# A change to a kernel

A Trainium2 kernel in Tile. Each change is traced through the code before it is run; then its result is given, and at the end why.

## The inputs

From the reference program:

~~~python
kernel_name = 'mk_conv_preact_d4_conv_nhwc96_26d54a'
~~~

The reference program's inputs, by name, type and shape:

~~~text
x: float32 [8, 48, 48, 96]
L0_conv_in_proj_w: float32 [384, 96]
L0_conv_conv_w: float32 [192, 1, 3, 3]
L0_conv_conv_b: float32 [192]
L0_conv_x_proj_weight: float32 [4, 38, 192]
L0_conv_dt_projs_weight: float32 [4, 192, 6]
L0_conv_dt_projs_bias: float32 [4, 192]
L0_conv_A_logs: float32 [768, 16]
L0_conv_Ds: float32 [768]
L0_conv_out_norm_w: float32 [192]
L0_conv_out_norm_b: float32 [192]
L0_conv_out_proj_w: float32 [96, 192]
L1_conv_in_proj_w: float32 [384, 96]
L1_conv_conv_w: float32 [192, 1, 3, 3]
L1_conv_conv_b: float32 [192]
L1_conv_x_proj_w: float32 [4, 48, 192]
L1_conv_dt_proj_w: float32 [4, 192, 16]
L1_conv_dt_proj_b: float32 [4, 192]
L1_conv_A_logs: float32 [768, 16]
L1_conv_Ds: float32 [768]
L1_conv_ln_gamma: float32 [192]
L1_conv_ln_beta: float32 [192]
L1_conv_out_proj_w: float32 [96, 192]
L2_conv_in_proj_w: float32 [384, 96]
L2_conv_conv_w: float32 [192, 1, 3, 3]
L2_conv_conv_b: float32 [192]
L2_conv_x_proj_w: float32 [4, 38, 192]
L2_conv_dt_proj_w: float32 [4, 192, 6]
L2_conv_dt_proj_b: float32 [4, 192]
L2_conv_A_logs: float32 [768, 16]
L2_conv_Ds: float32 [768]
L2_conv_out_norm_g: float32 [192]
L2_conv_out_norm_b: float32 [192]
L2_conv_out_proj_w: float32 [96, 192]
L3_conv_in_proj_w: float32 [96, 384]
L3_conv_conv_w: float32 [192, 1, 3, 3]
L3_conv_conv_b: float32 [192]
L3_conv_x_proj_w: float32 [192, 38]
L3_conv_dt_proj_w: float32 [6, 192]
L3_conv_dt_proj_b: float32 [192]
L3_conv_A_log: float32 [192, 16]
L3_conv_D_skip: float32 [192]
L3_conv_out_proj_w: float32 [192, 96]
L3_conv_ln_g: float32 [192]
L3_conv_ln_b: float32 [192]
~~~

## The kernel

This version passes the check below. Parts that the changes do not touch are left out, as marked.

~~~python
from contextlib import ExitStack
import concourse.bass as bass
import concourse.tile as tile
from concourse import mybir
from concourse._compat import with_exitstack
F32 = mybir.dt.float32
BF16 = mybir.dt.bfloat16
AF = mybir.ActivationFunctionType
ALU = mybir.AluOpType
ENGINES = (
    mybir.EngineType.PE, mybir.EngineType.DVE, mybir.EngineType.Activation,
    mybir.EngineType.Pool, mybir.EngineType.SP,
)
P = 128
NB, H, W, DM = 8, 48, 48, 96
L = H * W
DIN = 192
NS = 16
NLAYER = 4
# ... lines 20 to 26 left out
EDGE = 4 * W
QUAD = 4
ROWS = 10
CHUNKS = [(r * W, min(ROWS, H - r) * W) for r in range(0, H, ROWS)]
NCH = len(CHUNKS)
BANK = 512
SCAN = 16 * W
SCANS = [(s, min(SCAN, L - s)) for s in range(0, L, SCAN)]
EROWS = 3
ECHUNKS = [(r * W, min(EROWS, H - r) * W) for r in range(0, H, EROWS)]
C_CONVW, C_CONVB, C_DTB, C_ALOG, C_D, C_G, C_B = 0, 9, 10, 14, 78, 82, 83
# ... lines 38 to 41 left out
    o, at = {}, 0
# ... lines 43 to 53 left out
def ss2d_layers_kernel(ctx: ExitStack, tc: tile.TileContext, x_in, consts, weights, out):
    nc = tc.nc
    cpool = ctx.enter_context(tc.tile_pool(name="const", bufs=1))
    wpool = ctx.enter_context(tc.tile_pool(name="w", bufs=2))
    dpool = ctx.enter_context(tc.tile_pool(name="diag", bufs=1))
    upool = ctx.enter_context(tc.tile_pool(name="u", bufs=4))
    ddpool = ctx.enter_context(tc.tile_pool(name="dd", bufs=2))
    ypool = ctx.enter_context(tc.tile_pool(name="y", bufs=1))
    rpool = ctx.enter_context(tc.tile_pool(name="brow", bufs=2))
    cbpool = ctx.enter_context(tc.tile_pool(name="cb", bufs=9))
    bbpool = ctx.enter_context(tc.tile_pool(name="bb", bufs=3))
    apool = ctx.enter_context(tc.tile_pool(name="da", bufs=5))
    capool = ctx.enter_context(tc.tile_pool(name="carry", bufs=2))
    tmp = ctx.enter_context(tc.tile_pool(name="tmp", bufs=3))
    sm1 = ctx.enter_context(tc.tile_pool(name="sm1", bufs=1))
    sm2 = ctx.enter_context(tc.tile_pool(name="sm2", bufs=2))
    dram = ctx.enter_context(tc.tile_pool(name="dram", bufs=2, space=bass.MemoryType.DRAM))
    pacc = ctx.enter_context(tc.tile_pool(name="pacc", bufs=1, space=bass.MemoryType.PSUM))
    pb = ctx.enter_context(tc.tile_pool(name="pb", bufs=2, space=bass.MemoryType.PSUM))
    psum = ctx.enter_context(tc.tile_pool(name="psum", bufs=2, space=bass.MemoryType.PSUM))
# ... lines 74 to 76 left out
    ident = cst[:, 0:P]
    mean_w = cst[:, P : 2 * P]
    group_w = cst[0:DM, 2 * P : 2 * P + DM]
# ... lines 80 to 83 left out
    ln_eps = cpool.tile([P, 1], F32, name="ln_eps")
# ... lines 85 to 90 left out
    PARTS = 3
# ... lines 92 to 95 left out
    for b in range(2):
# ... lines 97 to 102 left out
        nc.vector.tensor_copy(
            pick2[:, :, 64 * b : 64 * b + 64],
            sel[: 2 * NR, b, :].unsqueeze(2).to_broadcast([2 * NR, NS, 64]),
        )
    nc.vector.tensor_copy(pick, sel[:NR, 0, :])
    mine = cpool.tile([P, 2], F32, name="mine")
# ... lines 109 to 117 stand in the diff
            self.rank = r = RANKS[l]
            self.nx = nx(r)
            cols, n = weight_columns(r)
            wt = wpool.tile([P, n], F32, name=f"w_{l}", tag="w")
            nc.sync.dma_start(wt, weights[l])
            part = {k: wt[:, a:b] for k, (a, b) in cols.items()}
            self.inw = part["inw"][0:DM]
            self.xp = part["xp"].rearrange("p (t f m) -> p t f m", t=2, f=2)
            self.dtw = part["dtw"].rearrange("p (k d) -> p k d", k=4)
            self.outw = part["outw"].rearrange("p (t c) -> p t c", t=2)
            self.par = part["par"].rearrange("p (t c) -> p t c", t=2)
            self.diag = None
        def derive(self):
# ... lines 131 to 144 stand in the diff
                mybir.AxisListType.X, ALU.max,
            )
            self.dsum = wpool.tile([P, 2], F32, name=f"dsum_{l}", tag="dsum")
# ... lines 148 to 158 stand in the diff
        def column(self, t, c):
            return self.par[:, int(t == 2), c : c + 1]
    layers = {}
    xs = {}
    state = {}
# ... lines 164 to 167 left out
    def silu(o, i, **kw):
        with tc.issue_after(nc.scalar.activation(o, i, AF.Silu, **kw).ins):
            nc.scalar.preload_act_table_set("natural_log_exp_and_others")
    def bank():
        return psum.tile([P, BANK], F32, name="ps", tag="ps")
# ... lines 173 to 183 stand in the diff
        def padded(name):
            pad = tmp.tile([P, H + 2, W + 2], F32, name=name, tag="tmp")
            nc.gpsimd.memset(pad[:, 0 : H + 2 : H + 1, :], 0.0)
            nc.gpsimd.memset(pad[:, 1 : H + 1, 0 : W + 2 : W + 1], 0.0)
# ... lines 188 to 194 stand in the diff
                ps = bank()
                for j in range(9):
                    dy, dx = divmod(j, 3)
                    nc.tensor.matmul(
                        ps[:, :m],
                        ly.diag[:, int(t == 2), j, :],
                        pad[:, r0 + dy : r0 + dy + nr, dx : dx + W],
# ... lines 202 to 242 stand in the diff
            yield from ly.derive()
        pad2 = padded(f"pad2_{l}_{p}")
# ... lines 245 to 266 stand in the diff
                nc.sync.dma_start(x, src[b])
            for _ in range(4):
                yield
            st = sm1.tile([DM, NCH, 6], F32, name="st", tag="st")
            for i, (c0, m) in enumerate(CHUNKS):
                nc.vector.bn_stats(st[:, i, :], x[:, c0 : c0 + m])
                if i % 2 == 1:
                    yield
            mv = sm1.tile([DM, 2], F32, name="mv", tag="mv")
# ... lines 276 to 298 stand in the diff
            q0 = 64 * b
            for c0, m in CHUNKS:
                r0, nr = c0 // W, m // W
                rows = slice(1 + r0, 1 + r0 + nr)
                ps = bank()
# ... lines 304 to 310 stand in the diff
                ps = bank()
# ... lines 312 to 318 stand in the diff
                )
# ... lines 320 to 379 stand in the diff
        c.dts = sm2.tile([64, SCAN], F32, name="dts", tag="dts")
        for b in c.batches:
            q0 = 32 * b if c.t == 2 else 0
# ... lines 383 to 386 left out
    def prepare(c):
        l, p, t, ph, d = c.l, c.p, c.t, c.ph, c.d
        ly, s = layers[l], state[l, p]
# ... lines 390 to 443 left out
    def pieces(m):
        return [(z, min(BANK, m - z)) for z in range(0, m, BANK)]
    def columns_of(l, t, ph, d, n):
        k = ph + 2 * d
        return layers[l].a[:, int(t == 2), k * NS + n : k * NS + n + 1]
    def picked(t, n):
# ... lines 450 to 459 stand in the diff
    class Chunk:
        def __init__(self, l, p, t, ph, d, i, group):
            self.l, self.p, self.t, self.ph, self.d, self.group = l, p, t, ph, d, group
            self.c0, self.m = SCANS[i if d == 0 else len(SCANS) - 1 - i]
            self.first, self.last = i == 0, i == len(SCANS) - 1
            self.batches = range(2) if t == 2 else (t,)
            self.brow = self.acc = self.dts = None
            self.cb, self.da, self.rq, self.b = {}, {}, {}, {}
# ... lines 468 to 495 left out
        def load(self, n):
            s, m, at = state[self.l, self.p], self.m, slice(self.c0, self.c0 + self.m)
            if n == 0:
                self.brow = rpool.tile([2 * NR, SCAN], BF16, name="brow", tag="brow")
# ... lines 500 to 506 stand in the diff
            for b in self.batches:
                o = cb[64 * b : 64 * b + 64] if self.t == 2 else cb
                rows = s["xd"][self.ph, b, row : row + 1, at]
                nc.sync.dma_start(
                    o[:, :m], rows.to_broadcast([64 if self.t == 2 else P, m])
                )
# ... lines 513 to 534 left out
        def scan(self, n):
            m = self.m
            way = (lambda z: z) if self.d == 0 else (lambda z: z[:, ::-1])
            carries = self.group["carry"]
            start = 0.0 if self.first else carries[:, n : n + 1]
            da, c = self.da.pop(n), self.cb[n][:, :m]
# ... lines 541 to 547 stand in the diff
            else:
                h = self.rq.pop(n)
                nc.vector.tensor_mul(b, h, b)
                nc.vector.tensor_tensor_scan(
                    way(h), ones.to_broadcast([P, m]), way(b), start, ALU.mult, ALU.add
                )
                nc.gpsimd.tensor_mul(c, c, da)
            nc.gpsimd.tensor_mul(c, c, h)
# ... lines 556 to 595 stand in the diff
            self.c0, self.m = 0 if d == 0 else L - EDGE, EDGE
            self.at = slice(self.c0, self.c0 + EDGE)
            self.first, self.last = ph == d == 0, ph == d == 1
            self.batches = range(2) if t == 2 else (t,)
            self.brow = self.acc = self.dts = None
            self.cb, self.da, self.rq, self.b = {}, {}, {}, {}
# ... lines 602 to 618 left out
        def load(self, i):
            s = state[self.l, self.p]
            if i == 0:
                self.brow = rpool.tile([2 * NR, SCAN], BF16, name="brow", tag="brow")
# ... lines 623 to 629 stand in the diff
            self.cb[i] = cb = self.quad(cb)
            for b in self.batches:
                o = cb[64 * b : 64 * b + 64] if self.t == 2 else cb
                rows = s["xd"][self.ph, b, row : row + QUAD, self.at]
                nc.sync.dma_start(
                    o, rows.unsqueeze(0).to_broadcast([64 if self.t == 2 else P, QUAD, EDGE])
                )
        def decay(self, i):
            self.da[i] = da = self.quad(apool.tile([P, SCAN], F32, name="da", tag="da"))
            for j in range(QUAD):
                nc.scalar.activation(
                    da[:, j, :], self.dl, AF.Exp,
                    scale=columns_of(self.l, self.t, self.ph, self.d, QUAD * i + j),
                )
        def spread(self, i):
# ... lines 645 to 648 left out
            self.b[i] = b = self.quad(b, 2 * BANK // QUAD)
            for j in range(QUAD):
                k, w = picked(self.t, QUAD * i + j)
                nc.tensor.matmul(b[:, j, :], w, self.brow[:k, :EDGE], start=True, stop=True)
        def scan(self, i):
# ... lines 654 to 660 stand in the diff
                    way(h[:, j, :]), ones.to_broadcast([P, EDGE]), way(b[:, j, :]), 0.0,
                    ALU.mult, ALU.add,
                )
            nc.gpsimd.tensor_mul(c, c, self.da.pop(i))
            nc.gpsimd.tensor_mul(c, c, h)
        def add_up(self, i):
            if i == 0:
                self.acc = pacc.tile([P, 2 * BANK], F32, name="acc", tag="acc")
            c = self.cb.pop(i)
            for j in range(QUAD):
                nc.tensor.matmul(
                    self.acc[:, :EDGE], ident, c[:, j, :],
# ... lines 673 to 679 stand in the diff
                s["y", t] = ypool.tile([P, L], F32, name=f"y_{l}_{p}_{t}", tag="y")
                nc.scalar.activation(
                    s["y", t], s["u"][t], AF.Copy,
                    scale=layers[l].dsum[:, int(t == 2) : int(t == 2) + 1],
                )
            y, acc = s["y", t], self.acc[:, :EDGE]
            if self.ph == 0:
                v = y[:, self.at]
            else:
                w0 = self.at.start // H
                v = y.rearrange("p (h w) -> p w h", w=W)[:, w0 : w0 + EDGE // H, :]
                acc = acc.rearrange("p (w h) -> p w h", h=H)
            nc.vector.tensor_add(v, v, acc)
            if self.last:
                if t == 0:
                    s["yd"] = dram.tile([3, P, L], F32, name=f"yd_{l}_{p}", tag="yd")
                nc.sync.dma_start(s["yd"][t], y)
    def epilogue(l, p):
        ly, s = layers[l], state[l, p]
        gn, yd, src = s["gn"], s["yd"], x_store(l, p)
        dst = x_store(l + 1, p) if l + 1 < NLAYER else None
# ... lines 701 to 714 stand in the diff
        loaded = {}
        def load(i):
            at = slice(ECHUNKS[i][0], sum(ECHUNKS[i]))
            x = sm2.tile([DM, 2, EM], F32, name="ex", tag="ex")
            nc.sync.dma_start(x, src[:, :, at].rearrange("b c m -> c b m"))
            y = sm2.tile([P, 3, EM], F32, name="ey", tag="ey")
            nc.sync.dma_start(y, yd[:, :, at].rearrange("t p m -> p t m"))
            loaded[i] = x, y
        load(0)
        for _ in range(3):
            yield
        for i, (c0, m) in enumerate(ECHUNKS):
# ... lines 727 to 755 stand in the diff
                nc.scalar.activation(
                    yc[:, ts, :], yc[:, ts, :], AF.Identity,
                    bias=ly.column(t, C_B), scale=ly.column(t, C_G),
# ... lines 759 to 764 left out
            for b in range(2):
                nc.tensor.matmul(
                    ps[half(b), 2, :], ly.inw[:, DIN + P : 2 * DIN], xn[:, b, :],
                    start=True, stop=True,
# ... lines 769 to 812 stand in the diff
    def keep_order(a, b):
        last = {}
        info = mybir.DependencyInfo(mybir.DependencyClass.NoSync, mybir.DependencyReason.DATA)
        for i in tc._region_blocks()[0].instructions[a:b]:
            if i.engine in ENGINES:
                if i.engine in last:
                    tc.add_manual_dep(i, last[i.engine], info, reason="order")
                last[i.engine] = i.name
    groups = [(t, ph, d) for t in range(3) for ph in range(2) for d in range(2)]
    LAG = 4
    LOADS, DECAYS = 3, 2
    def run(pairs, short):
# ... lines 825 to 837 left out
        def begin(l, p):
            if l not in layers:
                layers[l] = Layer(l)
            return prologue(l, p, l in short)
        todo = list(units())
        def get_ready(k):
# ... lines 844 to 850 left out
            if k < len(todo):
                (l, p, _), c, n = todo[k]
                if n == 0 and c.first and l not in short:
                    c.group["carry"] = capool.tile([P, NS], F32, name="carry", tag="carry")
                c.spread(n)
            early(DECAYS, "weigh")
            for i in range(k + DECAYS if k else 1, min(k + DECAYS + 1, len(todo))):
                todo[i][1].decay(todo[i][2])
# ... lines 859 to 865 stand in the diff
        for k, ((l, p, unit), c, n) in enumerate(todo):
            at = pairs.index((l, p))
            following = pairs[at + 1] if at + 1 < len(pairs) else None
            if l in short and unit == 0:
                mark()
            per = NS // QUAD if l in short else NS
# ... lines 872 to 885 stand in the diff
                drain(coming)
            if n == 10 and coming_to + 1 < len(chunks):
# ... lines 888 to 893 stand in the diff
            if k >= LAG:
                (bl, bp, _), b, bn = todo[k - LAG]
                b.add_up(bn)
# ... lines 897 to 905 stand in the diff
            catch_up()
        drain(epilogue(*pairs[-1]))
    last = NLAYER - 1
    run([(l, p) for l in range(NLAYER) for p in range(NPAIR)], (last,))
    keep_order(*marks[:2])
    every = sm1.tile([P, 1], F32, name="every", tag="every")
    nc.vector.tensor_reduce(every, faded, mybir.AxisListType.X, ALU.min)
    ps = bank()
# ... lines 914 to 916 left out
    with tc.If(nc.values_load(again, min_val=0, max_val=1) > 0):
# ... lines 918 to 931 left out
    inw, cw, cb, xp, dtw, dtb, alog, ds, g, b, outw = (
        np.asarray(inputs[pre + n], dtype=np.float32) for n in names
    )
    r = RANKS[l]
    if l == 3:
        inw, outw = inw.T, outw.T
        xp = np.stack([xp.T] * 4)
# ... lines 939 to 946 left out
        for ph in range(2)
    ]
    par = np.concatenate(
        [
            cw.reshape(DIN, 9),
            cb.reshape(DIN, 1),
            dtb.T,
            alog.transpose(1, 0, 2).reshape(DIN, 4 * NS),
# ... lines 955 to 960 left out
    cols, n = weight_columns(r)
# ... lines 962 to 985 left out
    args = {
        n: nc.dram_tensor(n, a.shape, mybir.dt.from_np(a.dtype), kind="ExternalInput").ap()
        for n, a in arrays.items()
    }
# ... lines 990 to 997 left out
~~~

## The check

Each version is built for the chip and then run in the instruction-level simulator with its race detector on. The run must end, and the outputs must be finite and agree with the reference within bounds. A version can fail by a data race, a semaphore race, a deadlock, NaN or inf, wrong values, a read of memory that it has not written, or a refusal by the build. The simulator fills memory that was never written with NaN and refuses most reads of bytes that still belong to an earlier tile. Tile gives a tile its slot at its first write; tiles of one tag take their slots in the order in which the code first writes them, while other ready work may be reordered; a deadlock over slots is found when the kernel is built.

## Change 1, to the kernel above

~~~diff
--- before.py
+++ after.py
@@ -109,9 +109,19 @@
     nc.vector.tensor_reduce(
         mine, ident.rearrange("p (b q) -> p b q", b=2), mybir.AxisListType.X, ALU.add
     )
-    mean_2 = cpool.tile([P, 2, P], F32, name="mean_2")
+    off = cpool.tile([P, P], F32, name="off")
+    nc.scalar.activation(off, mean_w, AF.Copy, scale=-1.0)
+    off_2 = cpool.tile([P, 2, P], F32, name="off_2")
+    off_22 = cpool.tile([P, P], F32, name="off_22")
     for b in range(2):
-        nc.vector.tensor_scalar_mul(mean_2[:, b, :], mean_w, mine[:, b : b + 1])
+        nc.scalar.activation(off_2[:, b, :], off, AF.Copy, scale=mine[:, b : b + 1])
+        nc.scalar.copy(off_22[:, 64 * b : 64 * b + 64], off_2[:, b, 0:64])
+    centre = cpool.tile([P, P], F32, name="centre")
+    nc.vector.tensor_add(centre, ident, off)
+    centre_22 = cpool.tile([P, P], F32, name="centre_22")
+    nc.vector.tensor_add(centre_22, ident, off_22)
+    minus_group = cpool.tile([DM, DM], F32, name="minus_group")
+    nc.scalar.activation(minus_group, group_w, AF.Copy, scale=-1.0)
     class Layer:
         def __init__(self, l):
             self.l = l
@@ -131,14 +141,14 @@
             l = self.l
             self.outw_2 = wpool.tile([P, 2, DM], F32, name=f"outw2_{l}", tag="outw2")
             for b in range(2):
-                nc.vector.tensor_scalar_mul(
-                    self.outw_2[:, b, :], self.outw[:, 1, :], mine[:, b : b + 1]
+                nc.scalar.activation(
+                    self.outw_2[:, b, :], self.outw[:, 1, :], AF.Copy, scale=mine[:, b : b + 1]
                 )
             yield
             self.a = wpool.tile([P, 2, 4 * NS], F32, name=f"a_{l}", tag="a")
             nc.scalar.activation(self.a, self.par[:, :, C_ALOG : C_ALOG + 4 * NS], AF.Exp)
-            yield
-            nc.vector.tensor_scalar_mul(self.a, self.a, -1.0)
+            nc.scalar.activation(self.a, self.a, AF.Copy, scale=-1.0)
+            yield
             self.amax = wpool.tile([P, 2, 4], F32, name=f"amax_{l}", tag="amax")
             nc.vector.tensor_reduce(
                 self.amax, self.a.rearrange("p t (k n) -> p t k n", n=NS),
@@ -148,11 +158,18 @@
             nc.vector.tensor_reduce(
                 self.dsum, self.par[:, :, C_D : C_D + 4], mybir.AxisListType.X, ALU.add
             )
+            yield
+            self.skip = dpool.tile([P, 2, P], F32, name=f"skip_{l}", tag="skip")
+            for t in range(2):
+                nc.scalar.activation(
+                    self.skip[:, t, :], ident, AF.Copy, scale=self.dsum[:, t : t + 1]
+                )
             self.diag = dpool.tile([P, 2, 9, P], F32, name=f"diag_{self.l}", tag="diag")
             for t in range(2):
                 for j in range(9):
-                    nc.vector.tensor_scalar_mul(
-                        self.diag[:, t, j, :], ident, self.par[:, t, C_CONVW + j : C_CONVW + j + 1]
+                    nc.scalar.activation(
+                        self.diag[:, t, j, :], ident, AF.Copy,
+                        scale=self.par[:, t, C_CONVW + j : C_CONVW + j + 1],
                     )
                     if j % 3 == 2:
                         yield
@@ -173,11 +190,12 @@
     def ends(z):
         return z.rearrange("... (a m) -> ... a m", m=EDGE)[..., 0 : L // EDGE : L // EDGE - 1, :]
     place = {"tiles": 3}
+    GATED = "gated"
     def prologue(l, p, short=False):
         ly = layers[l]
         gn = sm2.tile([DM, 2, 2], F32, name=f"gn_{l}_{p}", tag="gn")
         xd = dram.tile([2, 2, ly.nx, L], F32, name=f"xd_{l}_{p}", tag=f"xd{ly.rank}")
-        xb = dram.tile([2, 2, PARTS, 3 * NS, L], BF16, name=f"xb_{l}_{p}", tag="xb")
+        xb = dram.tile([2, 2, PARTS, 2, NS, L], BF16, name=f"xb_{l}_{p}", tag="xb")
         u = [None, None, None]
         state[l, p] = {"gn": gn, "xd": xd, "xb": xb, "u": u}
         src = x_store(l, p)
@@ -188,7 +206,7 @@
             return pad
         def convolve(pad, t):
             while place["tiles"] < t:
-                yield
+                yield GATED
             u[t] = upool.tile([P, L], F32, name=f"u_{l}_{p}_{t}", tag="u")
             for c0, m in CHUNKS:
                 r0, nr = c0 // W, m // W
@@ -202,41 +220,13 @@
                         start=(j == 0),
                         stop=(j == 8),
                     )
-                    if j % 2 == 0:
-                        yield
-                silu(u[t][:, c0 : c0 + m], ps[:, :m], bias=ly.column(t, C_CONVB))
-                yield
-        def split(xt, jobs):
-            rows = slice(2 * ly.rank, 2 * ly.rank + 3 * NS)
-            held, steps = {}, {}
-            def first(i, c0, m, to):
-                held[i] = parts, rest = (
-                    sm2.tile([ly.nx, PARTS, SCAN // 2], BF16, name="parts", tag="parts"),
-                    sm2.tile([ly.nx, SCAN // 2], F32, name="rest", tag="rest"),
-                )
-                nc.scalar.copy(parts[:, 0, :m], xt[:, c0 : c0 + m])
-            def second(i, c0, m, to):
-                parts, rest = held[i]
-                nc.gpsimd.tensor_sub(rest[:, :m], xt[:, c0 : c0 + m], parts[:, 0, :m])
-            def third(i, c0, m, to):
-                parts, rest = held[i]
-                nc.scalar.copy(parts[:, 1, :m], rest[:, :m])
-            def fourth(i, c0, m, to):
-                parts, rest = held[i]
-                nc.gpsimd.tensor_sub(parts[:, 2, :m], rest[:, :m], parts[:, 1, :m])
-            def store(i, c0, m, to):
-                parts, rest = held.pop(i)
-                for z, o in to:
-                    nc.sync.dma_start(
-                        o.rearrange("k n t -> n k t"), parts[rows, :, z : z + o.shape[-1]]
-                    )
-            for i, job in enumerate(jobs):
-                for at, part in ((0, first), (1, second), (4, third), (5, fourth), (7, store)):
-                    steps.setdefault(4 * i + at, []).append((part, (i, *job)))
-            for i in range(max(steps) + 1):
-                for part, args in steps.get(i, ()):
-                    part(*args)
-                yield
+                    yield True
+                nc.scalar.activation(
+                    u[t][:, c0 : c0 + m], ps[:, :m], AF.Identity, bias=ly.column(t, C_CONVB)
+                )
+            yield
+            silu(u[t], u[t])
+            yield
         if ly.diag is None:
             for _ in range(4):
                 yield
@@ -245,22 +235,32 @@
         for b in range(2):
             x = tmp.tile([DM, L], F32, name=f"x_{l}_{p}_{b}", tag="tmp")
             if l == 0:
-                for c0, m in CHUNKS:
-                    q = m // 4
-                    ld = sm1.tile([P, 4, DM], F32, name="ld", tag="ld")
+                loaded = []
+                def load(c0, m):
+                    ld = sm2.tile([P, 4, DM], F32, name="ld", tag="ld")
                     nc.sync.dma_start(
-                        ld[:q],
+                        ld[: m // 4],
                         x_in[2 * p + b, c0 : c0 + m, :].rearrange("(q j) c -> q j c", j=4),
                     )
+                    loaded.append(ld)
+                load(*CHUNKS[0])
+                load(*CHUNKS[1])
+                for _ in range(3):
+                    yield
+                for i, (c0, m) in enumerate(CHUNKS):
+                    q, ld = m // 4, loaded[i]
                     ps = bank()
                     for j in range(4):
                         nc.tensor.transpose(
                             ps[0:DM, j * q : (j + 1) * q], ld[:q, j, :], ident[:q, :q]
                         )
+                    yield True
                     nc.scalar.copy(
                         x[:, c0 : c0 + m].rearrange("c (q j) -> c j q", j=4),
                         ps[0:DM, :m].rearrange("c (j q) -> c j q", j=4),
                     )
+                    if i + 2 < NCH:
+                        load(*CHUNKS[i + 2])
                     yield
                 nc.sync.dma_start(src[b], x)
             else:
@@ -276,23 +276,21 @@
             nc.vector.bn_aggr(mv, st.rearrange("p a b -> p (a b)"))
             yield
             ps = bank()
-            nc.tensor.matmul(ps[0:DM, 0:1], group_w, mv[:, 0:1], start=True, stop=True)
-            yield
+            nc.tensor.matmul(ps[0:DM, 0:1], minus_group, mv[:, 0:1], start=True, stop=True)
+            yield True
             mg = sm1.tile([DM, 1], F32, name="mg", tag="mg")
-            nc.vector.tensor_copy(mg, ps[0:DM, 0:1])
+            nc.scalar.copy(mg, ps[0:DM, 0:1])
             dv = sm1.tile([DM, 1], F32, name="dv", tag="dv")
-            nc.vector.tensor_sub(dv, mv[:, 0:1], mg)
-            nc.vector.tensor_mul(dv, dv, dv)
-            nc.vector.tensor_add(dv, dv, mv[:, 1:2])
+            nc.scalar.activation(dv, mv[:, 0:1], AF.Square, bias=mg)
+            nc.scalar.activation(dv, dv, AF.Identity, bias=mv[:, 1:2])
             yield
             ps = bank()
             nc.tensor.matmul(ps[0:DM, 0:1], group_w, dv, start=True, stop=True)
-            yield
+            yield True
             scale, shift = gn[:, b, 0:1], gn[:, b, 1:2]
             nc.scalar.activation(scale, ps[0:DM, 0:1], AF.Ln, bias=gn_eps[0:DM])
             nc.scalar.activation(scale, scale, AF.Exp, scale=-0.5)
-            nc.vector.scalar_tensor_tensor(shift, mg, -1.0, scale, ALU.mult, ALU.mult)
-            yield
+            nc.scalar.activation(shift, mg, AF.Copy, scale=scale)
             nc.scalar.activation(x, x, AF.Identity, bias=shift, scale=scale)
             yield
             pad = padded(f"pad_{l}_{p}_{b}")
@@ -304,7 +302,7 @@
                 nc.tensor.matmul(
                     ps[:, :m], ly.inw[:, 0:P], x[:, c0 : c0 + m], start=True, stop=True
                 )
-                yield
+                yield True
                 nc.scalar.copy(
                     pad[:, rows, 1 : W + 1], ps[:, :m].rearrange("p (r w) -> p r w", w=W)
                 )
@@ -312,7 +310,7 @@
                 nc.tensor.matmul(
                     ps[q0 : q0 + 64, :m], ly.inw[:, P:DIN], x[:, c0 : c0 + m], start=True, stop=True
                 )
-                yield
+                yield True
                 nc.scalar.copy(
                     pad2[q0 : q0 + 64, rows, 1 : W + 1],
                     ps[q0 : q0 + 64, :m].rearrange("p (r w) -> p r w", w=W),
@@ -320,60 +318,106 @@
             yield
             yield from convolve(pad, b)
         yield from convolve(pad2, 2)
+        steps = {}
+        def later(i, held, f, *args):
+            steps.setdefault(i, []).append((held, f, args))
+        def parts_of(o, ph, b, src, dst, rows, m):
+            got = {}
+            def fetch():
+                got["raw"] = raw = sm1.tile([P, L // 4], F32, name="raw", tag="raw")
+                for d in range(2):
+                    nc.sync.dma_start(raw[rows * d : rows * d + rows, :m], src(d))
+            def first():
+                got["parts"] = parts = sm1.tile([P, PARTS, L // 4], BF16, name="parts", tag="parts")
+                nc.scalar.copy(parts[: 2 * rows, 0, :m], got["raw"][: 2 * rows, :m])
+            def second():
+                got["rest"] = rest = sm1.tile([P, L // 4], F32, name="rest", tag="rest")
+                at = slice(0, 2 * rows)
+                nc.gpsimd.tensor_sub(rest[at, :m], got["raw"][at, :m], got["parts"][at, 0, :m])
+            def third():
+                nc.scalar.copy(got["parts"][: 2 * rows, 1, :m], got["rest"][: 2 * rows, :m])
+            def fourth():
+                parts, at = got["parts"], slice(0, 2 * rows)
+                nc.gpsimd.tensor_sub(parts[at, 2, :m], got["rest"][at, :m], parts[at, 1, :m])
+            def store():
+                for d in range(2):
+                    nc.sync.dma_start(dst(d), got["parts"][rows * d : rows * d + rows, :, :m])
+            for i, f in ((0, fetch), (3, first), (4, second), (7, third), (8, fourth), (11, store)):
+                later(o + i, False, f)
+        def project(ps, ph, b, half, z, o):
+            q = slice(64 * b, 64 * b + 64)
+            w = ly.xp[:, 0, ph, :] if half == 0 else ly.xp[q, 1, ph, :]
+            z = z(u[b]) if half == 0 else z(u[2])[q]
+            nc.tensor.matmul(ps[: ly.nx, o], w, z, start=(half == 0), stop=(half == 1))
+        def x_projection(i, ph, b):
+            o, got = 12 * i, {}
+            def put(ps, c0, m):
+                if "xt" not in got:
+                    got["xt"] = tmp.tile([ly.nx, L], F32, name=f"xt_{l}_{p}_{ph}_{b}", tag="tmp")
+                xt, r0, nr = got["xt"], c0 // W, m // W
+                if ph == 0:
+                    nc.scalar.copy(xt[:, c0 : c0 + m], ps[: ly.nx, :m])
+                else:
+                    nc.scalar.copy(
+                        xt.rearrange("p (w h) -> p h w", h=H)[:, r0 : r0 + nr, :],
+                        ps[: ly.nx, :m].rearrange("p (r w) -> p r w", w=W),
+                    )
+            def mul(half, c0, m):
+                if half == 0:
+                    got["ps"] = bank()
+                project(got["ps"], ph, b, half, lambda z: z[:, c0 : c0 + m], slice(0, m))
+            for j, (c0, m) in enumerate(CHUNKS):
+                later(o + 2 * j, True, mul, 0, c0, m)
+                later(o + 2 * j + 1, True, mul, 1, c0, m)
+                later(o + 2 * j + 2, False, lambda *a: put(got["ps"], *a), c0, m)
+            later(o + 11, False, lambda: nc.sync.dma_start(xd[ph, b], got["xt"]))
+            row = 2 * ly.rank
+            parts_of(
+                o + 15, ph, b,
+                lambda d: xd[ph, b, row + 2 * NS * d : row + 2 * NS * d + NS, :].rearrange(
+                    "n (q m) -> (n q) m", q=4
+                ),
+                lambda d: xb[ph, b, :, d].rearrange("k n (q m) -> (n q) k m", q=4),
+                4 * NS, L // 4,
+            )
+        def x_projection_of_ends(i, ph, b):
+            o, got = 3 * i, {}
+            def mul():
+                got["ps"] = ps = bank()
+                for e in range(2):
+                    def end(z):
+                        if ph == 0:
+                            return z[:, e * (L - EDGE) : e * (L - EDGE) + EDGE]
+                        w0 = e * (W - EDGE // H)
+                        return z.rearrange("p (h w) -> p w h", w=W)[:, w0 : w0 + EDGE // H, :]
+                    for half in range(2):
+                        project(ps, ph, b, half, end, slice(e * EDGE, e * EDGE + EDGE))
+            def put():
+                xt = tmp.tile([ly.nx, 2 * EDGE], F32, name=f"xe_{l}_{p}_{ph}_{b}", tag="tmp")
+                nc.scalar.copy(xt, got["ps"][: ly.nx, : 2 * EDGE])
+                nc.sync.dma_start(
+                    ends(xd[ph, b]), xt.rearrange("n (e m) -> n e m", e=2)
+                )
+            later(o, True, mul)
+            later(o + 1, False, put)
+            row = 2 * ly.rank
+            def end(d):
+                return slice(0, EDGE) if d == 0 else slice(L - EDGE, L)
+            parts_of(
+                o + 5, ph, b,
+                lambda d: xd[ph, b, row + 2 * NS * d : row + 2 * NS * d + NS, end(d)],
+                lambda d: xb[ph, b, :, d, :, end(d)].rearrange("k n m -> n k m"),
+                NS, EDGE,
+            )
         for ph in range(2):
             for b in range(2):
-                q = slice(64 * b, 64 * b + 64)
-                if short:
-                    xt = tmp.tile([ly.nx, 2 * EDGE], F32, name=f"xe_{l}_{p}_{ph}_{b}", tag="tmp")
-                    ps = bank()
-                    for e in range(2):
-                        o = ps[: ly.nx, e * EDGE : (e + 1) * EDGE]
-                        for i, (w, z) in enumerate(
-                            ((ly.xp[:, 0, ph, :], u[b]), (ly.xp[q, 1, ph, :], u[2][q]))
-                        ):
-                            if ph == 0:
-                                z = z[:, e * (L - EDGE) : e * (L - EDGE) + EDGE]
-                            else:
-                                z = z.rearrange("p (h w) -> p w h", w=W)
-                                z = z[:, e * (W - EDGE // H) : e * (W - EDGE // H) + EDGE // H, :]
-                            nc.tensor.matmul(o, w, z, start=(i == 0), stop=(i == 1))
-                    yield
-                    nc.scalar.copy(xt, ps[: ly.nx, : 2 * EDGE])
-                    nc.sync.dma_start(
-                        ends(xd[ph, b]), xt.rearrange("n (e m) -> n e m", e=2)
-                    )
-                    yield
-                    yield from split(xt, [(0, 2 * EDGE, [
-                        (e * EDGE, xb[ph, b, :, :, e * (L - EDGE) : e * (L - EDGE) + EDGE])
-                        for e in range(2)
-                    ])])
-                    continue
-                xt = tmp.tile([ly.nx, L], F32, name=f"xt_{l}_{p}_{ph}_{b}", tag="tmp")
-                for c0, m in CHUNKS:
-                    r0, nr = c0 // W, m // W
-                    ps = bank()
-                    nc.tensor.matmul(
-                        ps[: ly.nx, :m], ly.xp[:, 0, ph, :], u[b][:, c0 : c0 + m],
-                        start=True, stop=False,
-                    )
-                    nc.tensor.matmul(
-                        ps[: ly.nx, :m], ly.xp[q, 1, ph, :], u[2][q, c0 : c0 + m],
-                        start=False, stop=True,
-                    )
-                    yield
-                    if ph == 0:
-                        nc.scalar.copy(xt[:, c0 : c0 + m], ps[: ly.nx, :m])
-                    else:
-                        nc.scalar.copy(
-                            xt.rearrange("p (w h) -> p h w", h=H)[:, r0 : r0 + nr, :],
-                            ps[: ly.nx, :m].rearrange("p (r w) -> p r w", w=W),
-                        )
-                yield
-                nc.sync.dma_start(xd[ph, b], xt)
-                yield from split(xt, [
-                    (z, SCAN // 2, [(0, xb[ph, b, :, :, z : z + SCAN // 2])])
-                    for z in range(0, L, SCAN // 2)
-                ])
+                (x_projection_of_ends if short else x_projection)(2 * ph + b, ph, b)
+        for i in range(max(steps) + 1):
+            held = False
+            for holds, f, args in steps.get(i, ()):
+                f(*args)
+                held = held or holds
+            yield held
     HALF = SCAN // 2
     def load_dt(c):
         r = layers[c.l].rank
@@ -450,10 +494,12 @@
         if t == 2:
             return 2 * NR, pick2[:, n, :]
         return NR, pick[:, n : n + 1].to_broadcast([NR, P])
-    late_act, late_dve = [], []
+    late_act, late_sums = [], []
     def collected():
-        while late_dve:
-            late_dve.pop(0)()
+        some = bool(late_sums)
+        while late_sums:
+            late_sums.pop(0)()
+        return some
     def catch_up():
         while late_act:
             nc.scalar.copy(*late_act.pop(0))
@@ -500,7 +546,7 @@
                 for j, b in enumerate(self.batches):
                     nc.sync.dma_start(
                         self.brow[NR * j : NR * j + NR, :m],
-                        s["xb"][self.ph, b, :, 2 * NS * self.d : 2 * NS * self.d + NS, at],
+                        s["xb"][self.ph, b, :, self.d, :, at],
                     )
             row = 2 * layers[self.l].rank + 2 * NS * self.d + NS + n
             self.cb[n] = cb = cbpool.tile([P, SCAN], F32, name="cb", tag="cb")
@@ -541,7 +587,6 @@
             b = self.b.pop(n)[:, :m]
             if not self.pooled(n):
                 nc.vector.tensor_mul(b, self.du, b)
-            collected()
             if self.l < NLAYER - 1:
                 h = b if self.pooled(n) else da
                 nc.vector.tensor_tensor_scan(way(h), way(da), way(b), start, ALU.mult, ALU.add)
@@ -556,40 +601,48 @@
             if not self.last:
                 end = m - 1 if self.d == 0 else 0
                 late_act.append((carries[:, n : n + 1], h[:, end : end + 1]))
+        def halves(self, z):
+            return z.rearrange("p (a m) -> p a m", a=2)
+        def y_part(self, y):
+            if self.ph == 0:
+                return self.halves(y[:, self.c0 : self.c0 + self.m])
+            w0, nw = self.c0 // H, self.m // H
+            return y.rearrange("p (h w) -> p w h", w=W)[:, w0 : w0 + nw, :].rearrange(
+                "p (a w) h -> p a w h", a=2
+            )
         def add_up(self, n):
+            l, t, s = self.l, self.t, state[self.l, self.p]
             if n == 0:
-                self.acc = pacc.tile([P, 2 * BANK], F32, name="acc", tag="acc")
-            c = self.cb.pop(n)
-            for z, zm in pieces(self.m):
+                self.acc = pacc.tile([P, 2, BANK], F32, name="acc", tag="acc")
+                if self.ph == self.d == 0:
+                    w, z = layers[l].skip[:, int(t == 2), :], s["u"][t]
+                else:
+                    w, z = ident, s["y", t]
+                for a in range(2):
+                    nc.tensor.matmul(
+                        self.acc[:, a, : self.m // 2], w, self.y_part(z)[:, a],
+                        start=True, stop=False,
+                    )
+            c = self.halves(self.cb.pop(n)[:, : self.m])
+            for a in range(2):
                 nc.tensor.matmul(
-                    self.acc[:, z : z + zm], ident, c[:, z : z + zm],
-                    start=(n == 0), stop=(n == NS - 1),
+                    self.acc[:, a, : self.m // 2], ident, c[:, a, :],
+                    start=False, stop=(n == NS - 1),
                 )
             if n == NS - 1:
-                late_dve.append(self.collect)
+                late_sums.append(self.collect)
         def collect(self):
-            l, p, t = self.l, self.p, self.t
-            s, m, at = state[l, p], self.m, slice(self.c0, self.c0 + self.m)
-            acc = self.acc[:, :m]
-            if self.ph == 0:
-                if self.d == 0:
-                    if self.first:
-                        s["y", t] = ypool.tile([P, L], F32, name=f"y_{l}_{p}_{t}", tag="y")
-                    nc.vector.scalar_tensor_tensor(
-                        s["y", t][:, at], s["u"][t][:, at],
-                        layers[l].dsum[:, int(t == 2) : int(t == 2) + 1], acc, ALU.mult, ALU.add,
-                    )
-                else:
-                    nc.vector.tensor_add(s["y", t][:, at], s["y", t][:, at], acc)
-                return
-            y = s["y", t]
-            r0, nr = self.c0 // H, m // H
-            yv = y.rearrange("p (h w) -> p w h", w=W)[:, r0 : r0 + nr, :]
-            nc.vector.tensor_add(yv, yv, acc.rearrange("p (w h) -> p w h", h=H))
-            if self.d == 1 and self.last:
+            l, p, t, s = self.l, self.p, self.t, state[self.l, self.p]
+            if self.ph == self.d == 0 and self.first:
+                s["y", t] = ypool.tile([P, L], F32, name=f"y_{l}_{p}_{t}", tag="y")
+            acc = self.acc[:, :, : self.m // 2]
+            if self.ph == 1:
+                acc = acc.rearrange("p a (w h) -> p a w h", h=H)
+            nc.scalar.copy(self.y_part(s["y", t]), acc)
+            if self.ph == self.d == 1 and self.last:
                 if t == 0:
                     s["yd"] = dram.tile([3, P, L], F32, name=f"yd_{l}_{p}", tag="yd")
-                nc.sync.dma_start(s["yd"][t], y)
+                nc.sync.dma_start(s["yd"][t], s["y", t])
     class Edge:
         def __init__(self, l, p, t, ph, d):
             self.l, self.p, self.t, self.ph, self.d = l, p, t, ph, d
@@ -623,7 +676,7 @@
                 for j, b in enumerate(self.batches):
                     nc.sync.dma_start(
                         self.brow[NR * j : NR * j + NR, :EDGE],
-                        s["xb"][self.ph, b, :, 2 * NS * self.d : 2 * NS * self.d + NS, self.at],
+                        s["xb"][self.ph, b, :, self.d, :, self.at],
                     )
             row = 2 * layers[self.l].rank + 2 * NS * self.d + NS + QUAD * i
             cb = cbpool.tile([P, SCAN], F32, name="cb", tag="cb")
@@ -654,7 +707,6 @@
             way = (lambda z: z) if self.d == 0 else (lambda z: z[:, ::-1])
             b, h, c = self.b.pop(i), self.rq.pop(i), self.cb[i]
             nc.vector.tensor_mul(b, self.du.unsqueeze(1).to_broadcast([P, QUAD, EDGE]), b)
-            collected()
             nc.vector.tensor_mul(b, h, b)
             for j in range(QUAD):
                 nc.vector.tensor_tensor_scan(
@@ -673,7 +725,7 @@
                     start=(i == j == 0), stop=(QUAD * i + j == NS - 1),
                 )
             if QUAD * i + QUAD == NS:
-                late_dve.append(self.collect)
+                late_sums.append(self.collect)
         def collect(self):
             l, p, t, s = self.l, self.p, self.t, state[self.l, self.p]
             if self.first:
@@ -701,14 +753,16 @@
         EM = EROWS * W
         def half(b):
             return slice(64 * b, 64 * b + 64)
-        def over_channels(ps, z, tiles):
+        def over_channels(ps, z, own, own_2, tiles):
             for t in tiles:
-                for b in range(2) if t == 2 else (t,):
-                    o = ps[half(b), t, :] if t == 2 else ps[:, t, :]
-                    cols = slice(0, 64) if t == 2 else slice(0, P)
-                    nc.tensor.matmul(o, mean_w[:, cols], z[:, b, :], start=True, stop=False)
+                if t < 2:
+                    nc.tensor.matmul(ps[:, t, :], own, z[:, t, :], start=True, stop=False)
+                    nc.tensor.matmul(ps[:, t, :], off_2[:, t, :], z[:, 2, :], start=False, stop=True)
+                    continue
+                nc.tensor.matmul(ps[:, 2, :], own_2, z[:, 2, :], start=True, stop=False)
+                for b in range(2):
                     nc.tensor.matmul(
-                        o, mean_2[:, b, cols], z[:, 2, :], start=False, stop=True
+                        ps[half(b), 2, :], off[:, 0:64], z[:, b, :], start=False, stop=True
                     )
         def three():
             return bank()[:, : 3 * EM].rearrange("p (t m) -> p t m", t=3)
@@ -727,29 +781,28 @@
             at = slice(c0, c0 + m)
             x, y = loaded.pop(i)
             ps = three()
-            over_channels(ps, y, (0, 1))
-            yield
-            over_channels(ps, y, (2,))
+            over_channels(ps, y, centre, centre_22, (0, 1))
+            yield True
+            over_channels(ps, y, centre, centre_22, (2,))
             xn = sm1.tile([DM, 2, EM], F32, name="exn", tag="exn")
             for b in range(2):
                 nc.scalar.activation(
                     xn[:, b, :], x[:, b, :], AF.Identity,
                     bias=gn[:, b, 1:2], scale=gn[:, b, 0:1],
                 )
-            yield
+            yield True
             yc = sm1.tile([P, 3, EM], F32, name="eyc", tag="eyc")
-            nc.vector.tensor_sub(yc, y, ps)
-            yield
-            nc.scalar.activation(y, yc, AF.Square)
+            nc.scalar.copy(yc, ps)
+            nc.scalar.activation(y, ps, AF.Square)
             yield
             ps = three()
-            over_channels(ps, y, (0, 1))
-            yield
-            over_channels(ps, y, (2,))
-            yield
-            nc.scalar.activation(ps, ps, AF.Ln, bias=ln_eps)
+            over_channels(ps, y, off, off_22, (0, 1))
+            yield True
+            over_channels(ps, y, off, off_22, (2,))
+            yield True
+            nc.scalar.activation(ps, ps, AF.Ln, bias=ln_eps, scale=-1.0)
             nc.scalar.activation(ps, ps, AF.Exp, scale=-0.5)
-            yield
+            yield True
             nc.vector.tensor_mul(yc, yc, ps)
             yield
             for t, ts in ((0, slice(0, 2)), (2, slice(2, 3))):
@@ -769,44 +822,60 @@
                 )
             if i + 1 < len(ECHUNKS):
                 load(i + 1)
-            yield
+            yield True
             silu(ps, ps)
-            yield
+            yield True
             nc.vector.tensor_mul(yc, yc, ps)
             yield
-            ps = bank()[0:DM, : 2 * EM].rearrange("p (b m) -> p b m", b=2)
+            if dst is not None:
+                ps = bank()[0:DM, : 2 * EM].rearrange("p (b m) -> p b m", b=2)
+                nc.tensor.matmul(ps, ident[0:DM, 0:DM], x, start=True, stop=False)
+                for b in range(2):
+                    nc.tensor.matmul(
+                        ps[:, b, :], ly.outw[:, 0, :], yc[:, b, :], start=False, stop=False
+                    )
+                    nc.tensor.matmul(
+                        ps[:, b, :], ly.outw_2[:, b, :], yc[:, 2, :], start=False, stop=True
+                    )
+                yield True
+                nc.scalar.copy(x, ps)
+                yield
+                nc.sync.dma_start(dst[:, :, at].rearrange("b c m -> c b m"), x)
+                continue
+            q = m // 2
+            ps = bank()[:q, : 4 * DM].rearrange("q (h b c) -> q h b c", h=2, b=2)
+            for h in range(2):
+                z = slice(h * q, h * q + q)
+                for b in range(2):
+                    o = ps[:, h, b, :]
+                    nc.tensor.matmul(o, x[:, b, z], ident[0:DM, 0:DM], start=True, stop=False)
+                    nc.tensor.matmul(o, yc[:, b, z], ly.outw[:, 0, :], start=False, stop=False)
+                    nc.tensor.matmul(o, yc[:, 2, z], ly.outw_2[:, b, :], start=False, stop=True)
+            yield True
+            st = sm2.tile([P, 4, DM], F32, name="eo", tag="ld")
+            st = st[:q].rearrange("q (h b) c -> q h b c", h=2)
+            nc.scalar.copy(st, ps)
             for b in range(2):
-                nc.tensor.matmul(
-                    ps[:, b, :], ly.outw[:, 0, :], yc[:, b, :], start=True, stop=False
-                )
-                nc.tensor.matmul(
-                    ps[:, b, :], ly.outw_2[:, b, :], yc[:, 2, :], start=False, stop=True
-                )
-            yield
-            nc.vector.tensor_add(x, x, ps)
-            yield
-            if dst is not None:
-                nc.sync.dma_start(dst[:, :, at].rearrange("b c m -> c b m"), x)
-            if dst is None:
-                q = m // 4
-                for b in range(2):
-                    ps = bank()
-                    for j in range(4):
-                        nc.tensor.transpose(
-                            ps[:q, j * DM : (j + 1) * DM], x[:, b, j:m:4], ident[0:DM, 0:DM]
-                        )
-                    st = sm1.tile([EM // 4, 4, DM], F32, name="eo", tag="ld")
-                    nc.scalar.copy(st[:q], ps[:q, : 4 * DM].rearrange("q (j c) -> q j c", j=4))
-                    nc.sync.dma_start(
-                        out[2 * p + b, at, :].rearrange("(q j) c -> q j c", j=4), st[:q]
-                    )
-                    yield
+                nc.sync.dma_start(
+                    out[2 * p + b, at, :].rearrange("(h q) c -> q h c", h=2), st[:, :, b, :]
+                )
+            yield
         del state[l, p]
     def drain(g):
         for _ in g:
             pass
     def step(g):
-        return next(g, StopIteration) is not StopIteration
+        next(g, None)
+    class Side:
+        def __init__(self, g=(), total=1):
+            self.g, self.total, self.made, self.held = iter(g), total, 0, False
+    def side_step(*sides):
+        for s in sorted(sides, key=lambda s: (not s.held, s.made / s.total)):
+            got = next(s.g, s)
+            s.held = got is True
+            if got is not s and got is not GATED:
+                s.made += 1
+                return
     marks = []
     def mark():
         marks.append(len(tc._region_blocks()[0].instructions))
@@ -859,7 +928,8 @@
         drain(begin(*pairs[0]))
         chunks = list(dict.fromkeys(c for _, c, _ in todo))
         drain(prepare(chunks[0]))
-        behind = ahead = coming = iter(())
+        behind = ahead = Side()
+        coming = iter(())
         done = None
         mark()
         get_ready(0)
@@ -872,14 +942,14 @@
             all_units = len(groups) * (per if l in short else len(SCANS) * per)
             place["tiles"] = 3 * unit // all_units
             if done:
-                behind, done = epilogue(*done), None
-            if unit == LAG:
-                ahead = begin(*following) if following else iter(())
+                behind, done = Side(epilogue(*done), 210), None
+            if unit == LAG and following:
+                ahead = Side(begin(*following), 280)
             if n == 0:
                 drain(coming)
                 if unit + per == all_units:
-                    drain(behind)
-                    drain(ahead)
+                    drain(behind.g)
+                    drain(ahead.g)
                 coming_to = chunks.index(c) + 1
                 coming = prepare(chunks[coming_to]) if coming_to < len(chunks) else iter(())
             if n == max(0, per - 1 - DECAYS):
@@ -888,6 +958,7 @@
                 z = chunks[coming_to + 1]
                 if (z.l, z.p) == (l, p):
                     load_dt(z)
+            busy = collected()
             get_ready(k + 1)
             catch_up()
             c.scan(n)
@@ -897,9 +968,8 @@
                 if todo[k - LAG + 1][0][:2] != (bl, bp):
                     done = bl, bp
             step(coming)
-            for _ in range(10 if l in short else 1):
-                if not step(behind):
-                    step(ahead)
+            for _ in range(10 if l in short else 0 if busy else 1):
+                side_step(behind, ahead)
         for _, c, n in todo[-LAG:]:
             c.add_up(n)
             collected()
~~~

### Trace

1. Hunks in order.
 - Constants: `mean_2` goes; `off`, `off_2`, `off_22`, `centre`, `centre_22`, `minus_group` come in `cpool`.
 - `derive`: scalings move to ScalarE; a new `self.skip` [P,2,P], tag "skip", in `dpool` (bufs=1).
 - `xb` becomes [2,2,PARTS,2,NS,L]; both `brow` loads index `self.d`.
 - `convolve` yields `GATED`/`True`, with one Silu per tile; `split` goes.
 - Layer 0 load: "ld" moves to `sm2` with a two-deep prefetch. Group norm: negated mean on ScalarE.
 - x-projection: a step table, with `raw`, `parts`, `rest` in `sm1` (bufs=1).
 - `late_dve` becomes `late_sums`; `collected()` moves to the main loop.
 - `Chunk.add_up`/`collect`: `acc` is [P,2,BANK], seeded by a matmul with `skip` or `ident`.
 - Epilogue: centring and residual on PE; a new output layout.
 - Scheduling: `Side`, `side_step`, totals 210 and 280.

2. Constants. `off` = -mean_w. `off_2[:, b]` is scaled by column b of `mine`, and `off_22` gets both 64-column halves before `centre_22` reads it. AF.Copy with a [P,1] scale is the form `scale=layers[l].dsum[...]` already uses. Growth is 3456 - 1024 = 2432 bytes here, 1024 for skip, 1536 for "ld", and 8064 - 7680 = 384 for the parts. That is small, and the total cannot be formed because pool contents are left out.

3. Group norm. `mg` = -mean, so Square(mv0 + mg) plus variance is right, and `shift = mg * scale` is -mean*scale. This closes on `minus_group`.

4. `acc`. SCAN = 768, so there are 3 scans and m//2 = 384 ≤ 512; `acc[:, a]` is one bank. The seed has `start=True` once per bank and all later matmuls `start=False`, so `first_mm` clears each bank once, as the Trainium skill's PSUM page asks. For ph=1, m//H = 16 columns split as 2 x 8, and 8*48 = 384 matches. Does the seed see y after the previous chunk's copy? `add_up(15)` queues collect at k, `busy = collected()` runs it at k+1 before `b.add_up(0)`. It closes on that order.

5. Epilogue banks. `three()` holds 432 columns in one bank. Groups t=0, 1, 2 are each finished before the next `start=True`, and t=2's half matmuls follow its own start. A later start clears bits and not data, so finished sums stay. For the last layer, 4*96 = 384 columns and q = 72; `z = slice(h*q, ...)` agrees with "(h q) c -> q h c". The square uses the centred values, and `scale=-1.0` undoes the sign of `off`. This closes for `three()` and for the last layer.

6. `xb` layout. `parts_of` fetches d=0 rows at `row` and d=1 at `row + 2*NS`, which are the old B rows 0:16 and 32:48. Loads read `[ph, b, :, d, :, at]`, 3*16 = NR rows if NR is PARTS*NS. For the full case rows = 64, and 2*64 = 128 partitions of L//4 = 576. Names and shapes agree.

7. `skip`: who still reads the old tile when the next layer's is first written? It is read in `add_up` when `n == 0` and `self.ph == self.d == 0`. Per pair there are 12 groups of 3*16 = 48 units, 576 in all. The reads fall for t=0 near units 4, 20, 36; for t=1 near 196, 212, 228; for t=2 near 388, 404, 420.

 On the last pair of layer 0, `following` is layer 1, so at `unit == LAG` (4) `ahead = Side(begin(*following), 280)` starts. `ly.diag is None` there, so four yields pass and then `derive` runs. Its `skip` write comes after only a few more yields. With one side step a unit shared with `behind` at 280 to 210, roughly ahead-step 8 falls about unit 20. Even at a slower rate this is hundreds of units before 420.

 So `skip_1` is first written, in code order, before `skip_0` has had its t=1 and t=2 reads. With one slot, the ScalarE write must wait for those PE matmuls. Contrast `diag`, also one slot: its readers are in `convolve`, finished in layer 0's own prologue, which was drained by `drain(ahead.g)`.

8. Can ScalarE go past the waiting write? Free reordering could let it, as nothing but layer 1 reads `skip_1`. But `keep_order(*marks[:2])` adds `tc.add_manual_dep(i, last[i.engine], ...)` for each engine between the first two marks. The first mark stands before `get_ready(0)` and the second at `if l in short and unit == 0`, with `short` = layer 3. Layers 0 to 2 lie between them, the write included.

 So every later ScalarE instruction follows the `skip_1` write. The matmul reading `skip_0` at t=1 writes `acc`, one slot, freed by `nc.scalar.copy(self.y_part(...), acc)` of an earlier chunk, a later ScalarE instruction. It also follows on PE the sums whose decays are later ScalarE Exps. The cycle is: `skip_1` write, `skip_0` release, t=1 seed matmul, `acc` release, ScalarE copy, `skip_1` write. It is closed on every schedule.

9. The short layer's `parts`. `x_projection_of_ends` uses o = 3*i and `parts_of(o + 5)`. For i=0: fetch 5, first 8, second 9, third 12, fourth 13, store 16. For i=1: fetch 8, first 11. The first write of the i=1 `parts` at 11 comes before the i=0 `third` at 12, which writes the old tile on the same engine. `parts` has one slot. Layer 3's first prologue runs beside layer 2 inside the kept region, so ScalarE would wait at step 11 for its own step 12: a second cycle. In the full case o = 12*i: store is at 26 and the next first at 30, so that path closes.

10. Remaining. "ld": `load(*CHUNKS[i + 2])` is issued after the copy of chunk i, so its slot's readers are already written. `ps` has two slots: `prepare` holds at most one, and the two sides together at most one, since a held side is preferred by `not s.held`. `put` at 2j+2 is registered before the next `mul` at that step, so `got["ps"]` is the right bank.

11. Weighing. The arithmetic and the PSUM groups traced in steps 4 and 5 close. The one-slot `skip`, rewritten for the next layer while the current one still needs it, closes a cycle under the kept engine order; `parts` in the short prologue closes another. Both are slot deadlocks, found when the kernel is built, and neither depends on timing. The forecast is a deadlock, with the `skip` of layer 1 met first.

Verdict before the run: it deadlocks (chance of passing: 6 in 100).

### Result

The version deadlocked.

~~~text
DeadlockException: Deadlock detected!
Tile gn_0_2_10330 (needed by I-11083, InstActivation from kernel.py::291) is waiting for a slot of tag 'gn' of pool 'sm2' (bufs=2); all of that tag's slots are held by gn_0_0_148, gn_0_1_817.
Tile ps_11104 (needed by I-11105, InstMatmult from kernel.py::759) is waiting for a slot of tag 'ps' (without tag= or offset=, a tile's tag is its name) of pool 'psum' (bufs=2); all of that tag's slots are held by ps_11066, ps_11081.
Tile cb_11131 (needed by I-11132, InstDMACopy from kernel.py::556) is waiting for a slot of tag 'cb' (without tag= or offset=, a tile's tag is its name) of pool 'cb' (bufs=9); all of that tag's slots are held by cb_10969, cb_10986, cb_11006, cb_11022, cb_11038, cb_11054, cb_11068, cb_11087, cb_11111.
If the tiles on a line above must be live at the same time, raise bufs= for their tag or give some of them another tag.
  line 1061, in kernel: with tile.TileContext(nc) as tc:
~~~

## Why change 1 failed

Another version passed the same check. Against the failing version (the hunks that bear on the fault; 4 others are left out):

~~~diff
--- before.py
+++ after.py
@@ -64,6 +64,7 @@
     bbpool = ctx.enter_context(tc.tile_pool(name="bb", bufs=3))
     apool = ctx.enter_context(tc.tile_pool(name="da", bufs=5))
     capool = ctx.enter_context(tc.tile_pool(name="carry", bufs=2))
+    gnpool = ctx.enter_context(tc.tile_pool(name="gn", bufs=3))
     tmp = ctx.enter_context(tc.tile_pool(name="tmp", bufs=3))
     sm1 = ctx.enter_context(tc.tile_pool(name="sm1", bufs=1))
     sm2 = ctx.enter_context(tc.tile_pool(name="sm2", bufs=2))
@@ -159,7 +160,7 @@
                 self.dsum, self.par[:, :, C_D : C_D + 4], mybir.AxisListType.X, ALU.add
             )
             yield
-            self.skip = dpool.tile([P, 2, P], F32, name=f"skip_{l}", tag="skip")
+            self.skip = wpool.tile([P, 2, P], F32, name=f"skip_{l}", tag="skip")
             for t in range(2):
                 nc.scalar.activation(
                     self.skip[:, t, :], ident, AF.Copy, scale=self.dsum[:, t : t + 1]
@@ -193,7 +194,7 @@
     GATED = "gated"
     def prologue(l, p, short=False):
         ly = layers[l]
-        gn = sm2.tile([DM, 2, 2], F32, name=f"gn_{l}_{p}", tag="gn")
+        gn = gnpool.tile([DM, 2, 2], F32, name=f"gn_{l}_{p}", tag="gn")
         xd = dram.tile([2, 2, ly.nx, L], F32, name=f"xd_{l}_{p}", tag=f"xd{ly.rank}")
         xb = dram.tile([2, 2, PARTS, 2, NS, L], BF16, name=f"xb_{l}_{p}", tag="xb")
         u = [None, None, None]
@@ -381,7 +381,7 @@
                 4 * NS, L // 4,
             )
         def x_projection_of_ends(i, ph, b):
-            o, got = 3 * i, {}
+            o, got = 9 * i, {}
             def mul():
                 got["ps"] = ps = bank()
                 for e in range(2):
~~~

The message's first line names the fault: `gn_0_2` needs a slot of tag `gn` in `sm2` (bufs=2), while `gn_0_0` and `gn_0_1` hold both.

The old loop ran `if not step(behind): step(ahead)`, so the epilogue of pair 0 ended before pair 2's prologue began. There two slots sufficed. The new `side_step(behind, ahead)` shares steps by `s.made / s.total` (210 and 280). While pair 1 is computed, pair 2's prologue therefore reaches the first write of its `gn`, `nc.scalar.activation(scale, ps[0:DM, 0:1], AF.Ln, ...)`, with most of the 16 `ECHUNKS` of pair 0's epilogue still to come. Each of those reads `gn[:, b, 0:1]` on ScalarE. Pair 1's tile waits for its own epilogue, so three are live.

`keep_order` fixes each engine's order in this region. The write waits for `gn_0_0`, whose remaining readers stand behind it on ScalarE. The `ps` and `cb` lines are likely consequences: their releases need that write itself, which reads a `ps` tile, or work behind it.

The deciding rule, one slot per live tile under a kept engine order, comes from the code and the message. `gnpool` with bufs=3 and `gnpool.tile` cure it. The move of `skip` to `wpool` and `9 * i` remove further slot cycles that this build did not report.

On a chip. The build stops while the instructions are being ordered, so no program exists and nothing reaches a chip.

The trace in hindsight. The forecast was right, but by another cause: the message names `gn`, which no step counted. Step 3 checked only the group norm's arithmetic.

Step 11 is false in "with the `skip` of layer 1 met first": the build stops in layer 0 at `gn_0_2`, during pair 1, whereas `skip_1` is written during layer 0's last pair.

Steps 7 to 9 recount correctly: 576 units, t=1 reads at 196, 212 and 228, and `third` at 12 after the next `first` at 11. Both cycles follow from the code but were not run alone. The passing version has neither: `skip` has two slots in `wpool`, and `9 * i` puts the next `first` at 17, after `store` at 16. Step 8's use of `keep_order` is the mechanism that also decides `gn`.

To carry over. When a change interleaves two generators that formerly ran one after the other, under a kept engine order, count for every tag they share how many tiles are live at once, small statistics tiles included, against its bufs. Find the earliest such first write before naming which cycle is met first.
